# A change to a kernel

A Trainium2 kernel in raw Bass. Each change is traced through the code before it is run; then its result is given, and at the end why.

## The inputs

From the reference program:

~~~python
kernel_name = 'mk_gnn_preln_d4_gnn_r32_a25cd8'
~~~

The reference program's inputs, by name, type and shape:

~~~text
x: float32 [3125, 128]
src: int32 [100000]
dst: int32 [100000]
edge_attr_50: float32 [100000, 50]
edge_type_8: int32 [100000]
edge_weight: float32 [100000]
L0_gnn_W1l: float32 [128, 256]
L0_gnn_b1: float32 [256]
L0_gnn_W1r: float32 [128, 256]
L0_gnn_gamma: float32 [256]
L0_gnn_beta: float32 [256]
L0_gnn_W2l: float32 [256, 128]
L0_gnn_b2: float32 [128]
L0_gnn_W2r: float32 [256, 128]
L1_gnn_mlp_w1: float32 [50, 128]
L1_gnn_mlp_b1: float32 [128]
L1_gnn_mlp_w2: float32 [128, 128]
L1_gnn_mlp_b2: float32 [128]
L1_gnn_lin1_w: float32 [128, 128]
L1_gnn_lin2_w: float32 [128, 128]
L1_gnn_lin2_b: float32 [128]
L1_gnn_lin_w: float32 [128, 128]
L1_gnn_lin_b: float32 [128]
L2_gnn_w1: float32 [8, 128, 128]
L2_gnn_sl1: float32 [128, 128]
L2_gnn_b1: float32 [128]
L2_gnn_w2: float32 [8, 128, 128]
L2_gnn_sl2: float32 [128, 128]
L2_gnn_b2: float32 [128]
L3_gnn_kernel: float32 [128, 128]
L3_gnn_bias: float32 [128]
L3_gnn_skip_weight: float32 [128]
~~~

## The kernel

This version passes the check below. Parts that the changes do not touch are left out, as marked.

~~~python
import concourse.bass as bass
from concourse import mybir
from contextlib import ExitStack
import numpy as np
fp32 = mybir.dt.float32
bf16 = mybir.dt.bfloat16
i32 = mybir.dt.int32
ALU = mybir.AluOpType
ACT = mybir.ActivationFunctionType
AX = mybir.AxisListType
N_NODES = 3125
N_EDGES = 100000
D = 128
H2 = 2
N_GAUSS = 50
N_REL = 8
P = 128
N_TILES = -(-N_NODES // P)
NODES = N_TILES * P
CHUNK = P
GROUP = 4
G_EDGES = CHUNK * GROUP
SLOTS = 4
N_GROUPS = -(-N_EDGES // G_EDGES)
TURNS = N_GROUPS // SLOTS
EDGES = N_GROUPS * G_EDGES
AHEAD = N_GROUPS + SLOTS
WIN = 64
# ... lines 29 to 35 left out
EXP_CAP = 30.0
# ... lines 37 to 39 left out
class Tally:
    def __init__(self, sem):
        self.sem, self.value = sem, 0
    def at(self, n):
        return self.value + n
    def passed(self, n):
        self.value += n
def build_gnn(nc, a, out):
    with ExitStack() as ctx:
        def sb(name, shape, dt=fp32):
            return ctx.enter_context(nc.sbuf_tensor(name, shape, dt))
        def tally(name):
            return Tally(ctx.enter_context(nc.semaphore(name)))
        def scratch(name, shape, dt=fp32):
            return nc.dram_tensor(name, shape, dt, kind="Internal").ap()
        table = scratch("table", (NODES, D))
        rel_table = scratch("rel_table", (NODES * N_REL, D))
        min_dram = scratch("min_dram", (2, N_GROUPS))
        x_rows = sb("x_rows", [P, N_TILES, D])
        h_rows = sb("h_rows", [P, N_TILES, D])
        h_cols = sb("h_cols", [P, H2, NODES])
        m_cols = sb("m_cols", [P, NODES])
# ... lines 62 to 77 stand in the diff
        ident = sb("ident", [P, P])
        ones = sb("ones", [P, P])
        eps_t = sb("eps_t", [P, 1])
        w1lr = sb("w1lr", [P, 2, H2 * D])
        w2lr = sb("w2lr", [P, H2, 2 * D])
        bn_vec = sb("bn_vec", [P, 3, H2])
        mlp_w1 = sb("mlp_w1", [N_GAUSS, D])
        sq_w = sb("sq_w", [P, 7, D])
        MLP2, LIN1, LIN2, LIN, SL1, SL2, KER = range(7)
        rel_w = sb("rel_w", [P, 2, N_REL * D])
        vecs = sb("vecs", [P, 6])
        MLP_B1, LIN2_B, R_B1, R_B2, BIAS, SKIP = range(6)
# ... lines 90 to 93 left out
        b2_split = sb("b2_split", [P, GROUP, D], bf16)
        three_ones = sb("three_ones", [P, P], bf16)
# ... lines 96 to 100 left out
        dst_raw = agg[:, 0, 0:N_GROUPS * GROUP].bitcast(i32)
        dst_f = agg[:, 1, 0:N_GROUPS * GROUP]
        dst_groups_i = m_cols[0:MIN_ROWS, 0:2 * G_EDGES].rearrange("p (j e) -> p j e", j=2).bitcast(i32)
        dst_groups = m_cols[0:MIN_ROWS, 2 * G_EDGES:4 * G_EDGES].rearrange("p (j e) -> p j e", j=2)
        dst_lift = h_cols[0:MIN_ROWS, 0, 0:2 * G_EDGES].rearrange("p (j e) -> p j e", j=2)
        span = sb("span", [MIN_ROWS, 2, 2])
        span_row = sb("span_row", [1, N_GROUPS])
# ... lines 108 to 115 stand in the diff
        edges_in = tally("edges_in")
        chain_v = tally("chain_v")
        chain_s = tally("chain_s")
        chain_g = tally("chain_g")
        made_t = tally("made_t")
        taken_v = tally("taken_v")
        taken_s = tally("taken_s")
# ... lines 123 to 125 left out
        prepared = tally("prepared")
        wanted = tally("wanted")
        input_v = tally("input_v")
        idx_ready = tally("idx_ready")
        turn_begun = tally("turn_begun")
        gathered = [tally(f"gathered{i}") for i in range(SLOTS)]
        onehot_ready = tally("onehot_ready")
# ... lines 133 to 138 stand in the diff
        filt_ready = tally("filt_ready")
        w_ready = tally("w_ready")
        weighed = tally("weighed")
        def link(ins, t, eng):
            ins.then_inc(t.sem, 1)
            t.passed(1)
            eng.wait_ge(t.sem, t.value)
        def prepare():
            with nc.Block() as block:
                @block.sync
                def _(sp):
                    sp.dma_start(dst_groups_i, a["dst"].rearrange("(p j e) -> p j e", j=2, e=G_EDGES)).then_inc(edges_in.sem, 16)
# ... lines 151 to 154 left out
                    sp.dma_start(e_weight[:, :], a["weight_cols"]).then_inc(edges_in.sem, 16)
# ... lines 156 to 180 left out
                    sp.wait_ge(prepared.sem, 1)
# ... lines 182 to 184 left out
                    sp.dma_start(base_row[:, :], min_dram[0:1, :].broadcast_to([P, N_GROUPS])).then_inc(stage_out[0].sem, 16)
# ... lines 186 to 189 left out
                def _(pool):
                    link(nc.gpsimd.memset(ident[:, :], 0.0), chain_g, pool)
                    link(nc.gpsimd.affine_select(out=ident[:, :], in_=ident[:, :], compare_op=ALU.not_equal, fill=1.0,
                                                 base=0, pattern=[[-1, P]], channel_multiplier=1), chain_g, pool)
# ... lines 194 to 197 left out
                    link(nc.gpsimd.affine_select(out=three_ones[:, :], in_=three_ones[:, :], compare_op=ALU.is_gt, fill=0.0,
                                                 base=3, pattern=[[0, P]], channel_multiplier=-1), chain_g, pool)
                    nc.gpsimd.iota(iota_i, pattern=[[1, NODES]], base=0, channel_multiplier=0).then_inc(wanted.sem, 1)
                @block.scalar
                def _(act):
                    act.wait_ge(input_v.sem, 1)
                    nc.scalar.activation(cyc, cyc, ACT.Sin, scale=float(np.pi)).then_inc(taken_s.sem, 1)
                @block.vector
                def _(dve):
# ... lines 207 to 210 left out
                    link(nc.vector.tensor_reduce(span[:, 0, :], dst_lift, AX.X, ALU.min), chain_v, dve)
                    nc.vector.tensor_reduce(span[:, 1, :], dst_groups, AX.X, ALU.max).then_inc(prepared.sem, 1)
                    link(nc.vector.tensor_scalar(cyc, e_weight[:, :], 1.0 / 20.0, None, ALU.mult), chain_v, dve)
                    link(nc.vector.tensor_scalar(cyc_round, cyc, 12582912.0, None, ALU.add), chain_v, dve)
                    link(nc.vector.tensor_scalar(cyc_round, cyc_round, 12582912.0, None, ALU.subtract), chain_v, dve)
                    nc.vector.tensor_tensor(cyc, cyc, cyc_round, ALU.subtract).then_inc(input_v.sem, 1)
                    link(nc.vector.tensor_scalar(rel_idx[:, :], src_idx[:, :], float(N_REL), None, ALU.mult), chain_v, dve)
# ... lines 218 to 229 stand in the diff
                    link(nc.vector.tensor_copy(base_i[:, :], base_row[0:1, :]), chain_v, dve)
                    link(nc.vector.tensor_tensor(span_row[:, :], max_row[:, :], base_row[0:1, :], ALU.subtract), chain_v, dve)
                    link(nc.vector.tensor_reduce(span_max[:, :], span_row[:, :], AX.X, ALU.max), chain_v, dve)
                    link(nc.vector.tensor_copy(passes_i[:, :], span_max[:, :]), chain_v, dve)
                    link(nc.vector.tensor_scalar(passes_i[:, :], passes_i[:, :], WIN.bit_length() - 1, None,
                                                 ALU.arith_shift_right), chain_v, dve)
                    link(nc.vector.tensor_scalar(passes_i[:, :], passes_i[:, :], 1.0, None, ALU.add), chain_v, dve)
            for t, n in ((edges_in, 80), (prepared, 1), (wanted, 1), (input_v, 1), (taken_s, 1), (stored, 32), (stage_out[0], 32)):
                t.passed(n)
        def fold_biases():
            with nc.Block() as block:
                @block.tensor
                def _(pe):
                    nc.tensor.matmul(ps[0][:, 0:D], ones[:, :], sq_w[:, MLP2, :], start=True, stop=True)
                    nc.tensor.matmul(ps[0][:, D:2 * D], ones[:, :], sq_w[:, LIN, :], start=True, stop=True).then_inc(made_t.sem, 1)
                @block.gpsimd
                def _(pool):
                    nc.gpsimd.memset(agg[:, :, :], 0.0)
                @block.vector
                def _(dve):
# ... lines 250 to 265 left out
                    for j in range(GROUP):
                        last = nc.vector.tensor_copy(b2_split[:, j, :], b2_left[:, 0, :])
                    link(last, chain_v, dve)
            made_t.passed(1)
        def normalise(to_table=False):
            with nc.Block() as block:
                @block.vector
                def _(dve):
                    for t in range(N_TILES):
                        last = nc.vector.bn_stats(stats[:, t, :], x_rows[:, t, :])
                    link(last, chain_v, dve)
                    for t in range(N_TILES):
                        last = nc.vector.bn_aggr(mean_var[:, t, :], stats[:, t, :])
                    last.then_inc(input_v.sem, 1)
                    dve.wait_ge(prepared.sem, prepared.at(1))
                    link(nc.vector.reciprocal(ln_scale[:, :], ln_std[:, :]), chain_v, dve)
                    nc.vector.scalar_tensor_tensor(ln_shift[:, :], mean_var[:, :, 0], -1.0, ln_scale[:, :],
                                                   ALU.mult, ALU.mult).then_inc(input_v.sem, 1)
                    for g, (t, n) in enumerate(QUADS):
                        dve.wait_ge(made_t.sem, made_t.at(g + 1))
                        nc.vector.tensor_copy(h_cols[:, 0, t * P:(t + n) * P], ps[g % 4][:, 0:n * P]).then_inc(taken_v.sem, 1)
                @block.scalar
                def _(act):
                    act.wait_ge(input_v.sem, input_v.at(1))
                    nc.scalar.activation(ln_std[:, :], mean_var[:, :, 1], ACT.Sqrt, bias=eps_t[:, :]).then_inc(prepared.sem, 1)
                    act.wait_ge(input_v.sem, input_v.at(2))
                    for t in range(N_TILES):
                        nc.scalar.activation(h_rows[:, t, :], x_rows[:, t, :], ACT.Relu, bias=ln_shift[:, t:t + 1],
                                             scale=ln_scale[:, t:t + 1]).then_inc(rows_done.sem, 1)
                @block.tensor
                def _(pe):
                    for g, (t, n) in enumerate(QUADS):
# ... lines 298 to 300 left out
                        for i in range(n):
                            last = nc.tensor.transpose(ps[g % 4][:, i * P:(i + 1) * P], h_rows[:, t + i, :], ident[:, :])
                        last.then_inc(made_t.sem, 1)
                @block.sync
                def _(sp):
                    if to_table:
                        sp.wait_ge(rows_done.sem, rows_done.at(N_TILES))
                        sp.dma_start(table.rearrange("(t p) f -> p t f", p=P), h_rows[:, :, :]).then_inc(stored.sem, 16)
                        sp.wait_ge(stored.sem, stored.at(16))
# ... lines 310 to 312 left out
        def project(lhs, weights, residual=None):
            pairs = [(t, min(2, N_TILES - t)) for t in range(0, N_TILES, 2)]
            with nc.Block() as block:
                @block.tensor
                def _(pe):
                    for g, (t, n) in enumerate(pairs):
# ... lines 319 to 322 left out
                        for bank, ws in ((g % 4, weights), (4 + g % 4, residual or [])):
                            for i in range(n):
                                for k, w in enumerate(ws):
                                    last = nc.tensor.matmul(ps[bank][:, i * P:(i + 1) * P], lhs[k][:, (t + i) * P:(t + i + 1) * P], w,
# ... lines 327 to 329 left out
                def _(act):
                    for g, (t, n) in enumerate(pairs):
                        act.wait_ge(made_t.sem, made_t.at(g + 1))
                        nc.scalar.copy(h_rows[:, t:t + n, :].rearrange("p t f -> p (t f)"), ps[g % 4][:, 0:n * P]).then_inc(taken_s.sem, 1)
                @block.vector
                def _(dve):
                    if residual:
                        for g, (t, n) in enumerate(pairs):
                            dve.wait_ge(made_t.sem, made_t.at(g + 1))
                            xs = x_rows[:, t:t + n, :].rearrange("p t f -> p (t f)")
                            nc.vector.tensor_tensor(xs, xs, ps[4 + g % 4][:, 0:n * P], ALU.add).then_inc(taken_v.sem, 1)
                @block.sync
                def _(sp):
                    for t0, t1, g in ((0, 12, 6), (12, N_TILES, len(pairs))):
                        sp.wait_ge(taken_s.sem, taken_s.at(g))
                        sp.dma_start(table.rearrange("(t p) f -> p t f", p=P)[:, t0:t1, :], h_rows[:, t0:t1, :]).then_inc(stored.sem, 16)
                    sp.wait_ge(stored.sem, stored.at(32))
            for t, n in ((made_t, len(pairs)), (taken_s, len(pairs)), (taken_v, len(pairs) if residual else 0), (stored, 32)):
                t.passed(n)
        def project_relations(layer):
            half = N_REL * D // 2
            stage = h_rows[:, :, :].rearrange("p t f -> p (t f)")
            with nc.Block() as block:
                @block.tensor
                def _(pe):
                    for t in range(N_TILES):
# ... lines 356 to 358 left out
                        for s in range(2):
                            last = nc.tensor.matmul(ps[2 * (t % 4) + s][:, :], h_cols[:, 0, t * P:(t + 1) * P],
# ... lines 361 to 363 left out
                def _(dve):
                    for t in range(N_TILES):
                        if t >= 3:
                            dve.wait_ge(stage_out[t % 3].sem, stage_out[t % 3].at(16 * (t // 3)))
                        dve.wait_ge(made_t.sem, made_t.at(t + 1))
                        o = (t % 3) * N_REL * D
                        nc.vector.tensor_copy(stage[:, o:o + half], ps[2 * (t % 4)][:, :]).then_inc(taken_v.sem, 1)
                @block.scalar
                def _(act):
                    for t in range(N_TILES):
                        if t >= 3:
                            act.wait_ge(stage_out[t % 3].sem, stage_out[t % 3].at(16 * (t // 3)))
                        act.wait_ge(made_t.sem, made_t.at(t + 1))
                        o = (t % 3) * N_REL * D + half
                        nc.scalar.copy(stage[:, o:o + half], ps[2 * (t % 4) + 1][:, :]).then_inc(taken_s.sem, 1)
                @block.sync
                def _(sp):
                    for t in range(N_TILES):
# ... lines 382 to 384 left out
                        sp.dma_start(rel_table[t * P * N_REL:(t + 1) * P * N_REL, :].rearrange("(p r) f -> p (r f)", r=N_REL),
                                     stage[:, o:o + N_REL * D]).then_inc(stage_out[t % 3].sem, 16)
# ... lines 387 to 393 left out
        def by_columns(weights, inputs, takes):
            with nc.Block() as block:
                @block.tensor
                def _(pe):
                    for g, (c, n) in enumerate(COLS):
                        if g >= 4:
                            pe.wait_ge(taken_s.sem, taken_s.at(g - 3))
                        for k, (w, h) in enumerate(zip(weights, inputs)):
                            last = nc.tensor.matmul(ps[g % 4][:, 0:n], w, h[:, c:c + n], start=(k == 0), stop=(k == len(weights) - 1))
                        last.then_inc(made_t.sem, 1)
                @block.scalar
                def _(act):
                    for g, (c, n) in enumerate(COLS):
                        act.wait_ge(made_t.sem, made_t.at(g + 1))
                        takes(ps[g % 4][:, 0:n], c, n).then_inc(taken_s.sem, 1)
            for t in (made_t, taken_s):
                t.passed(len(COLS))
        def add_transposed(to_out=False):
            with nc.Block() as block:
                @block.tensor
                def _(pe):
                    for g, (t, n) in enumerate(QUADS):
                        if g >= 4:
                            pe.wait_ge(taken_v.sem, taken_v.at(g - 3))
                        for i in range(n):
                            last = nc.tensor.transpose(ps[g % 4][:, i * P:(i + 1) * P], m_cols[:, (t + i) * P:(t + i + 1) * P], ident[:, :])
                        last.then_inc(made_t.sem, 1)
                @block.vector
                def _(dve):
                    for g, (t, n) in enumerate(QUADS):
                        dve.wait_ge(made_t.sem, made_t.at(g + 1))
                        xs = x_rows[:, t:t + n, :].rearrange("p t f -> p (t f)")
                        nc.vector.tensor_tensor(xs, xs, ps[g % 4][:, 0:n * P], ALU.add).then_inc(taken_v.sem, 1)
                @block.sync
                def _(sp):
                    if to_out:
                        whole = N_NODES // P
                        for n, (t, k) in enumerate(QUADS):
                            sp.wait_ge(taken_v.sem, taken_v.at(n + 1))
                            full = min(t + k, whole) - t
                            if full:
                                sp.dma_start(out[t * P:(t + full) * P, :].rearrange("(t p) f -> p t f", p=P),
                                             x_rows[:, t:t + full, :]).then_inc(stored.sem, 16)
                            else:
                                sp.dma_start(out[whole * P:N_NODES, :], x_rows[0:N_NODES - whole * P, whole, :]).then_inc(stored.sem, 16)
                        sp.wait_ge(stored.sem, stored.at(16 * len(QUADS)))
# ... lines 440 to 580 stand in the diff
            return takes
        def mean_columns():
            with nc.Block() as block:
                @block.vector
                def _(dve):
                    nc.vector.tensor_tensor(m_cols[:, :], agg[:, 0, 0:NODES], agg[:, 1, 0:NODES], ALU.mult)
        def count_inverses():
            with nc.Block() as block:
                @block.vector
                def _(dve):
                    link(nc.vector.tensor_scalar(agg[:, 1, :], agg[:, 1, :], 1.0, None, ALU.max), chain_v, dve)
                    nc.vector.reciprocal(agg[:, 1, :], agg[:, 1, :])
# ... lines 593 to 595 left out
                def _(pool):
                    nc.gpsimd.memset(agg[:, 0, :], 0.0)
        def sage_hidden():
# ... lines 599 to 607 left out
            with nc.Block() as block:
                @block.vector
                def _(dve):
                    for f, src in ((0, stage), (1, h_cols[:, 1, :])):
                        for i, (c, n) in enumerate(pieces):
                            last = nc.vector.bn_stats(stats[:, f * len(pieces) + i, :], src[:, c:c + n])
                    link(last, chain_v, dve)
                    for f in range(H2):
                        last = nc.vector.bn_aggr(mean_var[:, f, :], stats[:, f * len(pieces):(f + 1) * len(pieces), :]
                                                 .rearrange("p s k -> p (s k)"))
                    last.then_inc(input_v.sem, 1)
                    dve.wait_ge(prepared.sem, prepared.at(1))
# ... lines 620 to 624 left out
                def _(act):
                    act.wait_ge(input_v.sem, input_v.at(1))
                    nc.scalar.activation(ln_std[:, 0:H2], mean_var[:, 0:H2, 1], ACT.Sqrt, bias=eps_t[:, :]).then_inc(prepared.sem, 1)
                    act.wait_ge(input_v.sem, input_v.at(2))
                    for f, src in ((0, stage), (1, h_cols[:, 1, :])):
                        nc.scalar.activation(h_cols[:, f, :], src[:, 0:NODES], ACT.Relu, bias=ln_shift[:, f:f + 1],
                                             scale=ln_scale[:, f:f + 1])
# ... lines 632 to 636 left out
                def _(dve):
                    nc.vector.tensor_scalar(into[:, 0:NODES], agg[:, 0, 0:NODES], 0.0, None, ALU.max)
        def selu_columns():
            with nc.Block() as block:
                @block.vector
                def _(dve):
                    nc.vector.tensor_scalar(m_cols[:, :], agg[:, 0, 0:NODES], 0.0, None, ALU.min).then_inc(input_v.sem, 1)
                    dve.wait_ge(prepared.sem, prepared.at(1))
# ... lines 645 to 650 left out
                def _(act):
                    act.wait_ge(input_v.sem, input_v.at(1))
                    nc.scalar.activation(m_cols[:, :], m_cols[:, :], ACT.Exp).then_inc(prepared.sem, 1)
            input_v.passed(1)
            prepared.passed(1)
        def shifted_softplus():
            by_columns([sq_w[:, LIN2, :]], [agg[:, 0, :]], lambda bank, c, n: nc.scalar.activation(
                h_cols[:, 0, c:c + n], bank, ACT.Identity, bias=vecs[:, LIN2_B:LIN2_B + 1]))
            with nc.Block() as block:
                @block.vector
                def _(dve):
                    nc.vector.tensor_scalar(m_cols[:, :], h_cols[:, 0, :], EXP_CAP, None, ALU.min).then_inc(input_v.sem, 1)
                    dve.wait_ge(prepared.sem, prepared.at(2))
                    nc.vector.tensor_tensor(m_cols[:, :], m_cols[:, :], h_cols[:, 0, :], ALU.max)
                @block.scalar
                def _(act):
                    act.wait_ge(input_v.sem, input_v.at(1))
                    nc.scalar.activation(m_cols[:, :], m_cols[:, :], ACT.Exp).then_inc(prepared.sem, 1)
                    act.wait_ge(prepared.sem, prepared.at(1))
                    nc.scalar.activation(m_cols[:, :], m_cols[:, :], ACT.Ln, bias=ones[:, 0:1]).then_inc(prepared.sem, 1)
            input_v.passed(1)
            prepared.passed(2)
        def project_residual():
            with nc.Block() as block:
                @block.tensor
                def _(pe):
                    for g, (t, n) in enumerate(QUADS):
                        if g >= 4:
                            pe.wait_ge(taken_v.sem, taken_v.at(g - 3))
                        for i in range(n):
                            last = nc.tensor.matmul(ps[g % 4][:, i * P:(i + 1) * P], m_cols[:, (t + i) * P:(t + i + 1) * P],
                                                    sq_w[:, LIN, :], start=True, stop=True)
                        last.then_inc(made_t.sem, 1)
                @block.vector
                def _(dve):
                    for g, (t, n) in enumerate(QUADS):
                        dve.wait_ge(made_t.sem, made_t.at(g + 1))
                        xs = x_rows[:, t:t + n, :].rearrange("p t f -> p (t f)")
                        nc.vector.tensor_tensor(xs, xs, ps[g % 4][:, 0:n * P], ALU.add).then_inc(taken_v.sem, 1)
# ... lines 690 to 707 left out
        edge_round(table, src_idx, weights=e_cut, filters=True, add_rows=LIN_B)
# ... lines 709 to 724 left out
        edge_round(table, src_idx, weights=e_weight)
# ... lines 726 to 731 left out
def kernel(**inputs):
# ... lines 733 to 736 left out
    def padded(name, n, fill):
        v = _np.asarray(inputs[name])
        return _np.concatenate([v, _np.full((n - v.shape[0],) + v.shape[1:], fill, v.dtype)])
    def edge_columns(name, groups, fill):
        return _np.ascontiguousarray(padded(name, groups * G_EDGES, fill).reshape(-1, P).T)
    arrays = {
        "x": padded("x", NODES, 0),
        "dst": padded("dst", EDGES, -1),
# ... lines 745 to 752 stand in the diff
    nc = _bacc.Bacc("TRN2", target_bir_lowering=False, num_devices=1)
    aps = {name: nc.dram_tensor(f"in_{name}", v.shape, _mybir.dt.from_np(v.dtype), kind="ExternalInput").ap()
           for name, v in arrays.items()}
    out = nc.dram_tensor("out_x", (N_NODES, D), _mybir.dt.float32, kind="ExternalOutput").ap()
    build_gnn(nc, aps, out)
    r = _run(nc, [{f"in_{name}": v for name, v in arrays.items()}], core_ids=[0])
    return r.results[0]["out_x"]
~~~

## The check

Each version is built for the chip and then run in the instruction-level simulator with its race detector on. The run must end, and the outputs must be finite and agree with the reference within bounds. A version can fail by a data race, a semaphore race, a deadlock, NaN or inf, wrong values, a read of memory that it has not written, or a refusal by the build. The simulator fills memory that was never written with NaN and refuses most reads of bytes that still belong to an earlier tile.

## Change 1, to the kernel above

~~~diff
--- before.py
+++ after.py
@@ -62,16 +62,16 @@
         agg = sb("agg", [P, 2, AGG])
         src_idx = sb("src_idx", [P, AHEAD * GROUP], i32)
         rel_idx = sb("rel_idx", [P, AHEAD * GROUP], i32)
-        dst_rel = sb("dst_rel", [P, N_GROUPS * GROUP])
-        e_weight = sb("e_weight", [P, N_GROUPS * GROUP])
-        e_cut = sb("e_cut", [P, N_GROUPS * GROUP])
+        dst_rel = sb("dst_rel", [P, (N_GROUPS + 1) * GROUP])
+        e_weight = sb("e_weight", [P, (N_GROUPS + 1) * GROUP])
+        e_cut = sb("e_cut", [P, (N_GROUPS + 1) * GROUP])
         base_row = sb("base_row", [P, N_GROUPS])
         base_i = sb("base_i", [1, N_GROUPS], i32)
         passes_i = sb("passes_i", [1, 1], i32)
         iota_f = sb("iota_f", [P, NODES])
         cur_idx = sb("cur_idx", [P, SLOTS, GROUP], i32)
         rows = sb("rows", [P, SLOTS, GROUP, D])
-        onehot = sb("onehot", [P, GROUP, WIN])
+        onehot = sb("onehot", [P, 2, GROUP, WIN])
         attr = sb("attr", [N_GAUSS, SLOTS, G_EDGES])
         soft = sb("soft", [P, 2, G_EDGES])
         filt = sb("filt", [P, 2, G_EDGES])
@@ -108,8 +108,8 @@
         span_max = sb("span_max", [1, 1])
         max_row = sb("max_row", [1, N_GROUPS])
         type_i = h_cols[:, 0, 1024:1024 + AHEAD * GROUP].bitcast(i32)
-        cyc = h_cols[:, 1, 0:N_GROUPS * GROUP]
-        cyc_round = h_cols[:, 1, 1024:1024 + N_GROUPS * GROUP]
+        cyc = h_cols[:, 1, 0:(N_GROUPS + 1) * GROUP]
+        cyc_round = h_cols[:, 1, 1024:1024 + (N_GROUPS + 1) * GROUP]
         iota_i = h_rows[:, :, :].rearrange("p t f -> p (t f)").bitcast(i32)
         ps = [ctx.enter_context(nc.psum_tensor(f"ps{i}", [P, BANK], fp32)) for i in range(8)]
         loaded = tally("loaded")
@@ -133,6 +133,8 @@
         scattered = tally("scattered")
         summed = tally("summed")
         attr_in = [tally(f"attr_in{i}") for i in range(SLOTS)]
+        attr_done = tally("attr_done")
+        exp_ready = tally("exp_ready")
         z_ready = tally("z_ready")
         z_capped = tally("z_capped")
         ln_ready = tally("ln_ready")
@@ -218,12 +220,13 @@
                     link(nc.vector.tensor_tensor(rel_idx[:, :], rel_idx[:, :], type_i, ALU.add), chain_v, dve)
                     link(nc.vector.tensor_copy(dst_f, dst_raw), chain_v, dve)
                     dve.wait_ge(wanted.sem, 1)
-                    link(nc.vector.tensor_copy(iota_f[:, :], iota_i), chain_v, dve)
+                    link(nc.vector.tensor_copy(iota_f[:, 0:NODES], iota_i), chain_v, dve)
+                    nc.vector.memset(dst_rel[:, N_GROUPS * GROUP:], -1.0).then_inc(summed.sem, 1)
                     dve.wait_ge(taken_s.sem, 1)
                     link(nc.vector.tensor_tensor(cyc, cyc, cyc, ALU.mult), chain_v, dve)
                     link(nc.vector.tensor_scalar(e_cut[:, :], cyc, -1.0, 1.0, ALU.mult, ALU.add), chain_v, dve)
                     dve.wait_ge(stage_out[0].sem, 32)
-                    link(nc.vector.tensor_tensor(dst_rel[:, :].rearrange("p (g j) -> p g j", j=GROUP),
+                    link(nc.vector.tensor_tensor(dst_rel[:, 0:N_GROUPS * GROUP].rearrange("p (g j) -> p g j", j=GROUP),
                                                  dst_f.rearrange("p (g j) -> p g j", j=GROUP),
                                                  base_row[:, :].rearrange("p (g o) -> p g o", o=1).broadcast_to([P, N_GROUPS, GROUP]),
                                                  ALU.subtract), chain_v, dve)
@@ -440,141 +443,183 @@
             for t in (made_t, taken_v):
                 t.passed(len(QUADS))
         rounds = [0]
-        column = nc.vector.alloc_register("column")
+        columns = [nc.vector.alloc_register(f"column{s}") for s in range(SLOTS)]
+        FIRST_AHEAD, FILT_AHEAD = 3, 1
+        firsts, capped, seconds = N_GROUPS + 3, N_GROUPS + 2, N_GROUPS + 1
         def edge_round(source, indices, weights=None, counts=False, filters=False, add_rows=None):
             r = rounds[0]
             rounds[0] += 1
-            first_group, first_idx = r * N_GROUPS, r * AHEAD
-            first_turn = r * TURNS
-            SUMS, W_BANK, Z_BANK = ps[0], ps[1], (ps[2], ps[3])
+            SUMS, W_BANK, Z_BANK = (ps[0], ps[1]), (ps[2], ps[3]), (ps[4], ps[5])
             planes = 2 if counts else 1
-            sums = SUMS[:, 0:planes * WIN].rearrange("p (a w) -> p a w", w=WIN)
+            def window_passes(eng):
+                return eng.value_load(passes_i[0:1, 0:1], min_val=1, max_val=NODES // WIN)
             with nc.Block() as block:
                 @block.gpsimd
                 def _(pool):
-                    with pool.Fori(0, TURNS) as turn:
-                        for s in range(SLOTS):
-                            pool.wait_ge(idx_ready.sem, turn * SLOTS + (first_idx + s + 1))
-                            pool.sem_inc(turn_begun.sem, 1)
-                            for j in range(GROUP):
-                                nc.gpsimd.indirect_dma_start(rows[:, s, j, :], None, source,
-                                                             bass.IndirectOffsetOnAxis(ap=cur_idx[:, s, j:j + 1], axis=0)
-                                                             ).then_inc(gathered[s].sem, 16)
-                @block.sync
-                def _(sp):
-                    if filters:
+                    passes = window_passes(pool)
+                    with pool.Fori(0, passes) as w:
+                        first_idx = pool.snap((passes * r + w) * AHEAD, min_val=0)
+                        with pool.Fori(0, TURNS) as turn:
+                            for s in range(SLOTS):
+                                pool.wait_ge(idx_ready.sem, first_idx + turn * SLOTS + (s + 1))
+                                pool.sem_inc(turn_begun.sem, 1)
+                                for j in range(GROUP):
+                                    nc.gpsimd.indirect_dma_start(rows[:, s, j, :], None, source,
+                                                                 bass.IndirectOffsetOnAxis(ap=cur_idx[:, s, j:j + 1], axis=0)
+                                                                 ).then_inc(gathered[s].sem, 16)
+                if filters:
+                    @block.sync
+                    def _(sp):
                         cols = a["attr_cols"]
-                        for s in range(SLOTS):
-                            sp.dma_start(attr[:, s, :], cols[:, s * G_EDGES:(s + 1) * G_EDGES]).then_inc(attr_in[s].sem, 16)
-                        with sp.Fori(1, TURNS) as turn:
+                        passes = window_passes(sp)
+                        with sp.Fori(0, passes) as w:
+                            first_z = sp.snap(w * firsts, min_val=0)
                             for s in range(SLOTS):
-                                sp.wait_ge(z_ready.sem, turn * SLOTS + (s + 1 - SLOTS))
-                                sp.dma_start(attr[:, s, :], cols[:, bass.ds(turn * (SLOTS * G_EDGES) + s * G_EDGES, G_EDGES)]
+                                sp.dma_start(attr[:, s, :], cols[:, s * G_EDGES:(s + 1) * G_EDGES]).then_inc(attr_in[s].sem, 16)
+                            with sp.Fori(1, TURNS) as turn:
+                                for s in range(SLOTS):
+                                    sp.wait_ge(z_ready.sem, first_z + turn * SLOTS + (s + 1 - SLOTS))
+                                    sp.dma_start(attr[:, s, :], cols[:, bass.ds(turn * (SLOTS * G_EDGES) + s * G_EDGES, G_EDGES)]
+                                                 ).then_inc(attr_in[s].sem, 16)
+                            for s in range(SLOTS):
+                                sp.wait_ge(z_ready.sem, first_z + (N_GROUPS - SLOTS + s + 1))
+                                sp.dma_start(attr[:, s, :], cols[:, EDGES + s * G_EDGES:EDGES + (s + 1) * G_EDGES]
                                              ).then_inc(attr_in[s].sem, 16)
-                        sp.wait_ge(z_ready.sem, N_GROUPS - SLOTS + 1)
-                        sp.dma_start(attr[:, 0, :], cols[:, EDGES:EDGES + G_EDGES]).then_inc(attr_in[0].sem, 16)
+                            sp.wait_ge(z_ready.sem, first_z + firsts)
+                            sp.sem_inc(attr_done.sem, 1)
+                            sp.wait_ge(attr_in[SLOTS - 1].sem, (w + 1) * (16 * (TURNS + 1)))
+                            sp.sem_inc(attr_done.sem, 1)
                 @block.tensor
                 def _(pe):
-                    passes = pe.value_load(passes_i[0:1, 0:1], min_val=1, max_val=NODES // WIN)
-                    def first_layer(slot, parity):
-                        nc.tensor.matmul(Z_BANK[parity][:, :], mlp_w1[:, :], attr[:, slot, :], start=True, stop=True
-                                         ).then_inc(z_ready.sem, 1)
-                    if filters:
-                        pe.wait_ge(attr_in[0].sem, 16)
-                        first_layer(0, 0)
-                    with pe.Fori(0, TURNS) as turn:
-                        for s in range(SLOTS):
-                            if filters:
-                                pe.wait_ge(attr_in[(s + 1) % SLOTS].sem, (turn + (1 if s + 1 < SLOTS else 2)) * 16)
-                                first_layer((s + 1) % SLOTS, (s + 1) % 2)
-                                pe.wait_ge(filt_ready.sem, turn * SLOTS + (s + 1))
+                    passes = window_passes(pe)
+                    with pe.Fori(0, passes) as w:
+                        q = passes * r + w
+                        first_idx = pe.snap(q * AHEAD, min_val=0)
+                        first_hot = pe.snap(q * (N_GROUPS + 1), min_val=0)
+                        first_load = pe.snap(q * TURNS, min_val=0)
+                        first_attr = pe.snap(w * (TURNS + 1), min_val=0)
+                        first_filt = pe.snap(w * seconds, min_val=0)
+                        def first_layer(slot, parity, load):
+                            pe.wait_ge(attr_in[slot].sem, (first_attr + load) * 16)
+                            nc.tensor.matmul(Z_BANK[parity][:, :], mlp_w1[:, :], attr[:, slot, :], start=True, stop=True
+                                             ).then_inc(z_ready.sem, 1)
+                        def second_layer(parity, filt_count):
+                            pe.wait_ge(filt_ready.sem, first_filt + filt_count)
+                            for j in range(GROUP):
+                                wj = W_BANK[parity][:, j * D:(j + 1) * D]
+                                nc.tensor.matmul(wj, filt[:, parity, j * P:(j + 1) * P], sq_w[:, MLP2, :], start=True, stop=False)
+                                last = nc.tensor.matmul(wj, three_ones[:, :], b2_split[:, j, :], start=False, stop=True)
+                            last.then_inc(w_ready.sem, 1)
+                        if filters:
+                            pe.wait_ge(idx_ready.sem, first_idx + SLOTS)
+                            first_layer(0, 0, 1)
+                            first_layer(1, 1, 1)
+                            second_layer(0, 1)
+                            first_layer(2, 0, 1)
+                        with pe.Fori(0, TURNS) as turn:
+                            for s in range(SLOTS):
+                                if filters:
+                                    pe.wait_ge(weighed.sem, w * N_GROUPS + turn * SLOTS + (s + 1))
+                                else:
+                                    pe.wait_ge(gathered[s].sem, (first_load + turn + 1) * (16 * GROUP))
+                                pe.wait_ge(onehot_ready.sem, first_hot + turn * SLOTS + (s + 1))
+                                into = SUMS[s % 2]
                                 for j in range(GROUP):
-                                    wj = W_BANK[:, j * D:(j + 1) * D]
-                                    nc.tensor.matmul(wj, filt[:, s % 2, j * P:(j + 1) * P], sq_w[:, MLP2, :], start=True, stop=False)
-                                    last = nc.tensor.matmul(wj, three_ones[:, :], b2_split[:, j, :], start=False, stop=True)
-                                last.then_inc(w_ready.sem, 1)
-                            with pe.Fori(0, passes) as w:
-                                n = (turn * SLOTS + (first_group + s)) * passes + w
-                                if filters:
-                                    pe.wait_ge(weighed.sem, turn * SLOTS + (s + 1))
-                                else:
-                                    pe.wait_ge(gathered[s].sem, (turn + (first_turn + 1)) * (16 * GROUP))
-                                pe.wait_ge(onehot_ready.sem, n + 1)
-                                for j in range(GROUP):
-                                    last = nc.tensor.matmul(SUMS[:, 0:WIN], rows[:, s, j, :], onehot[:, j, :],
+                                    last = nc.tensor.matmul(into[:, 0:WIN], rows[:, s, j, :], onehot[:, s % 2, j, :],
                                                             start=(j == 0), stop=(j == GROUP - 1))
                                 if counts:
                                     for j in range(GROUP):
-                                        last = nc.tensor.matmul(SUMS[:, WIN:2 * WIN], ones[:, :], onehot[:, j, :],
+                                        last = nc.tensor.matmul(into[:, WIN:2 * WIN], ones[:, :], onehot[:, s % 2, j, :],
                                                                 start=(j == 0), stop=(j == GROUP - 1))
                                 last.then_inc(scattered.sem, 1)
+                                if filters:
+                                    second_layer((s + 1) % 2, turn * SLOTS + (s + 2))
+                                    first_layer((s + 3) % SLOTS, (s + 3) % 2, turn + (1 if s + 3 < SLOTS else 2))
                 if filters:
                     @block.scalar
                     def _(act):
-                        def logs(parity, count):
-                            act.wait_ge(z_capped.sem, count)
-                            link_s = nc.scalar.activation(soft[:, parity, :], soft[:, parity, :], ACT.Exp)
-                            link_s.then_inc(prepared.sem, 1)
-                            act.wait_ge(prepared.sem, count + exp_base)
-                            nc.scalar.activation(soft[:, parity, :], soft[:, parity, :], ACT.Ln, bias=ones[:, 0:1]).then_inc(ln_ready.sem, 1)
-                        exp_base = prepared.value
-                        logs(0, 1)
-                        with act.Fori(0, TURNS) as turn:
-                            for s in range(SLOTS):
-                                logs((s + 1) % 2, turn * SLOTS + (s + 2))
-                @block.vector
-                def _(dve):
-                    passes = dve.value_load(passes_i[0:1, 0:1], min_val=1, max_val=NODES // WIN)
+                        nc.scalar.preload_act_table_set("natural_log_exp_and_others")
+                        passes = window_passes(act)
+                        with act.Fori(0, passes) as w:
+                            first_cap = act.snap(w * capped, min_val=0)
+                            def logs(parity, count):
+                                act.wait_ge(z_capped.sem, first_cap + count)
+                                nc.scalar.activation(soft[:, parity, :], soft[:, parity, :], ACT.Exp).then_inc(exp_ready.sem, 1)
+                                act.wait_ge(exp_ready.sem, first_cap + count)
+                                nc.scalar.activation(soft[:, parity, :], soft[:, parity, :], ACT.Ln, bias=ones[:, 0:1]
+                                                     ).then_inc(ln_ready.sem, 1)
+                            logs(0, 1)
+                            logs(1, 2)
+                            with act.Fori(0, TURNS) as turn:
+                                for s in range(SLOTS):
+                                    logs(s % 2, turn * SLOTS + (s + 3))
+                @block.vector
+                def _(dve):
+                    passes = window_passes(dve)
                     if add_rows is not None:
                         row = row_vecs[:, add_rows, :].rearrange("p (o f) -> p o f", o=1).broadcast_to([P, N_TILES, D])
                         nc.vector.tensor_tensor(x_rows[:, :, :], x_rows[:, :, :], row, ALU.add)
-                    for s in range(SLOTS):
-                        nc.vector.tensor_copy(cur_idx[:, s, :], indices[:, s * GROUP:(s + 1) * GROUP]).then_inc(idx_ready.sem, 1)
-                    def cap(parity, count):
-                        dve.wait_ge(z_ready.sem, count)
-                        nc.vector.tensor_scalar(soft[:, parity, :], Z_BANK[parity][:, :], vecs[:, MLP_B1:MLP_B1 + 1], EXP_CAP,
-                                                ALU.add, ALU.min).then_inc(z_capped.sem, 1)
-                    def softplus(parity, count):
-                        dve.wait_ge(ln_ready.sem, count)
-                        nc.vector.scalar_tensor_tensor(filt[:, parity, :], Z_BANK[parity][:, :], vecs[:, MLP_B1:MLP_B1 + 1],
-                                                       soft[:, parity, :], ALU.add, ALU.max).then_inc(filt_ready.sem, 1)
-                    if filters:
-                        cap(0, 1)
-                        softplus(0, 1)
-                    with dve.Fori(0, TURNS) as turn:
+                    with dve.Fori(0, passes) as w:
+                        first_sum = dve.snap((passes * r + w) * N_GROUPS, min_val=0)
+                        first_load = dve.snap((passes * r + w) * TURNS, min_val=0)
+                        first_z = dve.snap(w * firsts, min_val=0)
+                        first_w = dve.snap(w * seconds, min_val=0)
+                        first_ln = dve.snap(w * capped, min_val=0)
+                        offset = dve.snap(w * WIN, min_val=0, max_val=NODES)
+                        window = iota_f[:, bass.ds(offset, WIN)]
+                        def one_hots(group, parity):
+                            if weights is None:
+                                off = dst_rel[:, bass.ds(group * GROUP, GROUP)].rearrange("p (j o) -> p j o", o=1)
+                                hot = nc.vector.tensor_tensor(onehot[:, parity, :, :],
+                                                              window.rearrange("p (o c) -> p o c", o=1).broadcast_to([P, GROUP, WIN]),
+                                                              off.broadcast_to([P, GROUP, WIN]), ALU.is_equal)
+                            else:
+                                for j in range(GROUP):
+                                    edge = bass.ds(group * GROUP + j, 1)
+                                    hot = nc.vector.tensor_scalar(onehot[:, parity, j, :], window, dst_rel[:, edge], weights[:, edge],
+                                                                  ALU.is_equal, ALU.mult)
+                            hot.then_inc(onehot_ready.sem, 1)
+                        def cap(parity, count):
+                            dve.wait_ge(z_ready.sem, first_z + count)
+                            nc.vector.tensor_scalar(soft[:, parity, :], Z_BANK[parity][:, :], vecs[:, MLP_B1:MLP_B1 + 1], EXP_CAP,
+                                                    ALU.add, ALU.min).then_inc(z_capped.sem, 1)
+                        def softplus(parity, count):
+                            dve.wait_ge(ln_ready.sem, first_ln + count)
+                            nc.vector.scalar_tensor_tensor(filt[:, parity, :], Z_BANK[parity][:, :], vecs[:, MLP_B1:MLP_B1 + 1],
+                                                           soft[:, parity, :], ALU.add, ALU.max).then_inc(filt_ready.sem, 1)
                         for s in range(SLOTS):
-                            if filters:
-                                cap((s + 1) % 2, turn * SLOTS + (s + 2))
-                                dve.wait_ge(w_ready.sem, turn * SLOTS + (s + 1))
-                                dve.wait_ge(gathered[s].sem, (turn + (first_turn + 1)) * (16 * GROUP))
-                                msg = rows[:, s, :, :].rearrange("p j f -> p (j f)")
-                                nc.vector.tensor_tensor(msg, msg, W_BANK[:, :], ALU.mult).then_inc(weighed.sem, 1)
-                            base = dve.value_load(base_i[0:1, bass.ds(turn * SLOTS + s, 1)], min_val=0, max_val=N_NODES)
-                            with dve.Fori(0, passes) as w:
-                                n = (turn * SLOTS + (first_group + s)) * passes + w
-                                win = iota_f[:, bass.ds(w * WIN, WIN)]
-                                if weights is None:
-                                    off = dst_rel[:, bass.ds((turn * SLOTS + s) * GROUP, GROUP)].rearrange("p (j o) -> p j o", o=1)
-                                    hot = nc.vector.tensor_tensor(onehot[:, :, :],
-                                                                  win.rearrange("p (o c) -> p o c", o=1).broadcast_to([P, GROUP, WIN]),
-                                                                  off.broadcast_to([P, GROUP, WIN]), ALU.is_equal)
-                                else:
-                                    for j in range(GROUP):
-                                        edge = bass.ds((turn * SLOTS + s) * GROUP + j, 1)
-                                        hot = nc.vector.tensor_scalar(onehot[:, j, :], win, dst_rel[:, edge], weights[:, edge],
-                                                                      ALU.is_equal, ALU.mult)
-                                hot.then_inc(onehot_ready.sem, 1)
-                                dve.wait_ge(scattered.sem, n + 1)
-                                dve.reg_alu(column, base + w * WIN, NODES, ALU.min)
-                                col = dve.snap(column, min_val=0, max_val=NODES)
-                                into = agg[:, 0:planes, bass.ds(col, WIN)]
-                                nc.vector.tensor_tensor(into, into, sums, ALU.add).then_inc(summed.sem, 1)
-                            nc.vector.tensor_copy(cur_idx[:, s, :], indices[:, bass.ds((turn * SLOTS + s + SLOTS) * GROUP, GROUP)]
-                                                  ).then_inc(idx_ready.sem, 1)
-                            if filters:
-                                softplus((s + 1) % 2, turn * SLOTS + (s + 2))
-            if filters:
-                prepared.passed(N_GROUPS + 1)
+                            nc.vector.tensor_copy(cur_idx[:, s, :], indices[:, s * GROUP:(s + 1) * GROUP]).then_inc(idx_ready.sem, 1)
+                        one_hots(0, 0)
+                        if filters:
+                            cap(0, 1)
+                            cap(1, 2)
+                            softplus(0, 1)
+                        with dve.Fori(0, TURNS) as turn:
+                            dve.load(columns, base_i[0:1, bass.ds(turn * SLOTS, SLOTS)])
+                            for s in range(SLOTS):
+                                if filters:
+                                    dve.wait_ge(w_ready.sem, first_w + turn * SLOTS + (s + 1))
+                                    dve.wait_ge(gathered[s].sem, (first_load + turn + 1) * (16 * GROUP))
+                                    msg = rows[:, s, :, :].rearrange("p j f -> p (j f)")
+                                    nc.vector.tensor_tensor(msg, msg, W_BANK[s % 2][:, :], ALU.mult).then_inc(weighed.sem, 1)
+                                    softplus((s + 1) % 2, turn * SLOTS + (s + 2))
+                                    cap(s % 2, turn * SLOTS + (s + 3))
+                                one_hots(turn * SLOTS + (s + 1), (s + 1) % 2)
+                                dve.reg_alu(columns[s], columns[s], offset, ALU.add)
+                                dve.reg_alu(columns[s], columns[s], NODES, ALU.min)
+                                column = dve.snap(columns[s], min_val=0, max_val=NODES)
+                                dve.wait_ge(scattered.sem, first_sum + turn * SLOTS + (s + 1))
+                                dve.wait_ge(summed.sem, first_sum + turn * SLOTS + (s + 1))
+                                into = agg[:, 0:planes, bass.ds(column, WIN)]
+                                nc.vector.tensor_tensor(into, into, SUMS[s % 2][:, 0:planes * WIN].rearrange("p (a w) -> p a w", w=WIN),
+                                                        ALU.add).then_inc(summed.sem, 1)
+                                nc.vector.tensor_copy(cur_idx[:, s, :], indices[:, bass.ds((turn * SLOTS + s + SLOTS) * GROUP, GROUP)]
+                                                      ).then_inc(idx_ready.sem, 1)
+                        dve.wait_ge(idx_ready.sem, (passes * r + w + 1) * AHEAD)
+                        dve.wait_ge(onehot_ready.sem, (passes * r + w + 1) * (N_GROUPS + 1))
+                        if filters:
+                            dve.wait_ge(w_ready.sem, first_w + seconds)
+                            dve.wait_ge(ln_ready.sem, first_ln + capped)
         def identity_plus(bias_col):
             def takes(bank, c, n):
                 return nc.scalar.activation(agg[:, 0, c:c + n], bank, ACT.Identity, bias=vecs[:, bias_col:bias_col + 1])
@@ -745,8 +790,8 @@
         "dst_cols": edge_columns("dst", N_GROUPS, -1),
         "src_cols": edge_columns("src", AHEAD, 0),
         "type_cols": edge_columns("edge_type_8", AHEAD, 0),
-        "weight_cols": edge_columns("edge_weight", N_GROUPS, 0),
-        "attr_cols": _np.ascontiguousarray(padded("edge_attr_50", EDGES + G_EDGES, 0).T),
+        "weight_cols": edge_columns("edge_weight", N_GROUPS + 1, 0),
+        "attr_cols": _np.ascontiguousarray(padded("edge_attr_50", EDGES + SLOTS * G_EDGES, 0).T),
     }
     for name in _DIRECT:
         arrays[name] = _np.ascontiguousarray(inputs[name])
~~~

### Trace

1. The hunks in order.
- `dst_rel`, `e_weight`, `e_cut` grow by one group; `onehot` gets two halves.
- `cyc`, `cyc_round` widen inside `h_cols`.
- New semaphores `attr_done`, `exp_ready`.
- The copy names `iota_f[:, 0:NODES]`; a memset fills the `dst_rel` tail and raises `summed` by 1; the subtract is cut to 784 columns.
- `edge_round` is rewritten: passes `w` outermost, SUMS in ps0/ps1, W in ps2/ps3, Z in ps4/ps5, new counter bases.
- `weight_cols` covers 197 groups; `attr_cols` has four spare groups.

2. Constants: N_GROUPS = 196, TURNS = 49, EDGES = 100352, AHEAD = 200, NODES = 3200, firsts = 199, capped = 198, seconds = 197. Growth is 1024 B for `onehot` plus 48 B, too small for a sum.

3. Preparation. `e_weight` has 788 columns and `weight_cols` supplies 788. `cyc` ends at 788 and `cyc_round` at 1812 of 3200, without overlap. `e_cut` is written whole from `cyc`. `dst_rel` columns 784 to 787 are written by the memset, the rest by the subtract, whose operands are all 784 wide. Does a wait order that memset before the read by `one_hots(196, 0)`? The wait on `summed` at group 0 asks for 1, which only the memset can give; the read is 195 groups later.

4. `idx_ready`. One pass makes 4 + 196 = 200 increments, equal to AHEAD. The gather of group g waits for base + g + 1. Group 4 needs 5, the copy at the end of group 0; group 195 needs 196, the copy at group 191. That copy follows `scattered` ≥ g + 1, so PE has read `rows[:, s]` and the gather has read `cur_idx`. The last four copies feed no gather. The next pass starts after DVE's wait for 200, so its prologue copies meet no open gather.

5. `gathered[s]`. Each turn adds 4 × 16 = 64, and the wait is (first_load + turn + 1) × 64. Pass 0, turn 0 gives 64, turn 48 gives 3136; pass 1 in the first round starts at 50 × 64 = 3200. A partial count cannot satisfy a wait, as the four DMAs of the next turn start only after the slot has been consumed. The Trainium skill's DMA page warns that mixed completions on a shared semaphore can fill an intermediate count; here each wait asks for the full total with no later load in flight.

6. One-hots. `one_hots(0,0)` is the prologue, then group g makes g + 1: 197 per pass, as `first_hot` counts. At step g the half (g+1)%2 was last read by matmul g−1. DVE passed `scattered` ≥ g at step g−1, so the half is free. At step 0 of a second pass the same holds through `scattered` 196. The unused write for group 196 is waited for by `onehot_ready` at the end of the pass.

7. SUMS. Matmul g+2 reuses the bank that add g reads. Without filters, PE waits for `onehot_ready` g+3, which step g+1 raises after add g on the same DVE. With filters, it also waits for `weighed` g+3. The PSUM page of the Trainium skill calls the VectorE queue strict FIFO, and the increment belongs to the later instruction's completion, after add g. No bank conflict arises. With `counts`, the second plane's `start` clears bits over the bank, but the first plane is finished and its data stays.

8. `agg`. Overlapping windows make consecutive adds read each other's writes. The wait `summed` ≥ first_sum + g + 1 covers the memset's 1 plus g earlier adds. At g = 0 of pass 1 it asks for 197, which is 1 + 196. It therefore never waits for the add it precedes.

9. `attr`. Per slot: one first load, 48 in the loop, one tail, so 50 per pass, as `first_attr` says. `first_layer` at step g takes group g+3: s = 0 takes slot 3, load turn + 1; s = 1 takes slot 0, load turn + 2. At turn 48 these are 49 and 50. Slot 3's fiftieth load is unread, but SP waits for `attr_in[3]` at 800(w+1) before the next pass. A reload waits for `z_ready` of the group that last used the slot. The tail index ends at EDGES + 2048, the new padded width.

10. Z and W. First layers: 3 + 196 = 199. Caps: 2 + 196 = 198. Second layers and softpluses: 1 + 196 = 197. Does `first_layer` g+3 overwrite Z still needed? `second_layer` g+1 just before it waits for softplus g+1, the last reader of that bank; cap g+2 reads the other. `second_layer` g+1 writes W half (g+1)%2, read by the multiply of group g−1, and `weighed` g+1 has passed. Softplus g+1 writes the `filt` half read by `second_layer` g−1, already under `w_ready` g+1.

11. `soft` and ScalarE. Cap g+2 refills the half that softplus g read one step earlier on the same DVE. Exp waits for `z_capped`, Ln for `exp_ready`, softplus for `ln_ready`; all three count 198 per pass. The named table set holds both exp and ln, by the ScalarE page of the Trainium skill. The old `prepared.passed(N_GROUPS + 1)` goes together with its increments.

12. Start and end with filters. PE makes z 1 and 2 and waits for filt 1; DVE caps 0 and 1, ACT makes ln 1, softplus 0 gives filt 1; then z 3. Step 0: `weighed` 1, softplus 1 on ln 2, cap 2 on z 3, while PE gives scattered 1 and then waits for filt 2. No cycle forms. At g = 195 the cap wants z 198, made at PE step 194, and softplus 196 wants ln 197. In a second pass PE restarts on `idx_ready` base + 4, after DVE's end wait for `ln_ready` 198; cap 197 has therefore left ps5.

13. Bounds. `offset = dve.snap(w * WIN, min_val=0, max_val=NODES)` slices `iota_f`, which is exactly 3200 wide. The declared limit permits 3200 + 64 = 3264. Does an access leave the tensor? `passes` is at most 50, so w ≤ 49, offset ≤ 3136 and the end is 3200. The declaration is loose, and the now pointless `0:NODES` hints at a once wider buffer. Whether the builder rejects on the declared limit is not shown. `column` is capped at NODES; AGG is left out, and the earlier kernel used the same limit.

14. Registers: `columns` receives four values from `base_i` at turn × 4, ending at 196; each is raised by `offset` and capped before `snap`. Counters without `r` (among them z, cap, filt, attr, weighed) serve the only filtered call among the printed lines.

15. Weighing: every count and reuse closes. The riskiest new access is the deeper Z pipeline, closed by `pe.wait_ge(filt_ready.sem, first_filt + filt_count)`. The loose limit in step 13 is the remaining risk, as a bounds refusal. The forecast is a pass with moderate confidence.

Verdict before the run: it passes the check (chance of passing: 60 in 100).

### Result

The version passed the check.

## Why change 1 passed

A near version failed with a data race:

~~~text
RaceCondition: Single-core race (core 0)
READ(agg) without proper synchronization with prior op WRITE(agg) which is DVE instruction #107, but this READ is only synchronized with DVE instructions through #106.
Prior Instruction I-639 : DVE TensorTensor out=[dt.float32@agg_set:R[DVE_tmp_642][[6528, 128], [3264, 2], [1, 64]]] in=[dt.float32@agg_set:R[DVE_tmp_642][[6528, 128], [3264, 2], [1, 64]], dt.float32@ps0_set:[[512, 128], [1, 128]]] op=AluOpType.add  update:S[summed]++1
[cut]
~~~

From that version to this one:

~~~diff
--- before.py
+++ after.py
@@ -222,5 +222,5 @@
                     dve.wait_ge(wanted.sem, 1)
                     link(nc.vector.tensor_copy(iota_f[:, 0:NODES], iota_i), chain_v, dve)
-                    nc.vector.memset(dst_rel[:, N_GROUPS * GROUP:], -1.0)
+                    nc.vector.memset(dst_rel[:, N_GROUPS * GROUP:], -1.0).then_inc(summed.sem, 1)
                     dve.wait_ge(taken_s.sem, 1)
                     link(nc.vector.tensor_tensor(cyc, cyc, cyc, ALU.mult), chain_v, dve)
@@ -610,4 +610,5 @@
                                 column = dve.snap(columns[s], min_val=0, max_val=NODES)
                                 dve.wait_ge(scattered.sem, first_sum + turn * SLOTS + (s + 1))
+                                dve.wait_ge(summed.sem, first_sum + turn * SLOTS + (s + 1))
                                 into = agg[:, 0:planes, bass.ds(column, WIN)]
                                 nc.vector.tensor_tensor(into, into, SUMS[s % 2][:, 0:planes * WIN].rearrange("p (a w) -> p a w", w=WIN),
@@ -615,4 +616,6 @@
                                 nc.vector.tensor_copy(cur_idx[:, s, :], indices[:, bass.ds((turn * SLOTS + s + SLOTS) * GROUP, GROUP)]
                                                       ).then_inc(idx_ready.sem, 1)
+                        dve.wait_ge(idx_ready.sem, (passes * r + w + 1) * AHEAD)
+                        dve.wait_ge(onehot_ready.sem, (passes * r + w + 1) * (N_GROUPS + 1))
                         if filters:
                             dve.wait_ge(w_ready.sem, first_w + seconds)
~~~

The easiest place to break was the running sum in `agg`. Each turn's groups add into windows at `column`, and windows of consecutive groups can overlap, so add g+1 reads what add g wrote on the same engine. The line that keeps it right is `dve.wait_ge(summed.sem, first_sum + turn * SLOTS + (s + 1))`. The memset's `.then_inc(summed.sem, 1)` supplies the first count, so the wait before add g asks for 1 plus the g earlier adds of the pass, on top of `first_sum`.

The near version lacked both. Its message names a READ of `agg` against the earlier WRITE, DVE instruction #107, an add with `S[summed]++1` and `ps0_set` as input: the increment existed, but nothing waited for it, and the READ was synchronized only through #106.

The old kernel printed no such wait either. There each add was preceded by its own `onehot_ready` and `scattered` exchange: PE waited for the one-hot that DVE issued after the previous add. Now `one_hots` for group g+1 is issued before add g, so in the rounds without filters `scattered` for g+1 no longer implies that add g is finished.

The rule is the message's; the Vector engine page reports that AWS's compiler likewise treats a same-engine read after write as needing a semaphore.

On a chip. No chip run of this version is shown, and a pass in the simulator leaves that open.

The trace in hindsight. The forecast was right, and step 8 decided it: it found the overlapping windows and counted the wait, 1 at the first group and 197 at the start of the second pass.

Step 13 is right that `offset` stays at 3136 or less, so the slice ends at 3200; the result settles its open doubt, since the build accepted the declared limit of 3200.

Step 6 speaks of one unused one-hot write per pass, and step 4 of the last four index copies; both are covered by the end waits, which ask for 197 and 200 per pass. Step 13's AGG and step 14's single filtered call rest on left-out lines; the message's 6528 and 3264 show AGG as 3264, which is NODES + WIN, so `column` at 3200 fits.

To carry over. When a change issues the next group's one-hot before the current add, check that for consecutive adds into overlapping windows of one buffer a wait or an explicit drain before the later add still implies that the previous add is finished, since Vector program order does not protect a read after write.
